# A change to a kernel

A Trainium2 kernel in raw Bass. Each change is traced through the code before it is run; then its result is given, and at the end why.

## The inputs

The reference program's inputs, by name, type and shape:

~~~text
x: float32 [3125, 256]
src: int32 [53125]
dst: int32 [53125]
edge_weight: float32 [53125]
L0_gnn_W1: float32 [256, 8, 32]
L0_gnn_a_src1: float32 [8, 32]
L0_gnn_a_dst1: float32 [8, 32]
L0_gnn_b1: float32 [256]
L0_gnn_W2: float32 [256, 1, 256]
L0_gnn_a_src2: float32 [1, 256]
L0_gnn_a_dst2: float32 [1, 256]
L0_gnn_b2: float32 [256]
L0_ffn_gate_w: float32 [256, 8]
L0_ffn_gate_b: float32 [8]
L0_ffn_W1: float32 [8, 256, 512]
L0_ffn_b1: float32 [8, 512]
L0_ffn_W2: float32 [8, 512, 256]
L0_ffn_b2: float32 [8, 256]
L1_gnn_W: float32 [256, 256]
L1_gnn_b: float32 [256]
L1_ffn_gate_w: float32 [256, 8]
L1_ffn_gate_b: float32 [8]
L1_ffn_w1: float32 [8, 256, 1024]
L1_ffn_b1: float32 [8, 1024]
L1_ffn_w2: float32 [8, 1024, 256]
L1_ffn_b2: float32 [8, 256]
~~~

## The kernel

This version passes the check below. Parts that the changes do not touch are left out, as marked.

~~~python
from contextlib import ExitStack
import numpy as np
import concourse.bass as bass
from concourse import mybir
F32 = mybir.dt.float32
BF16 = mybir.dt.bfloat16
I32 = mybir.dt.int32
U8 = mybir.dt.uint8
ALU = mybir.AluOpType
ACT = mybir.ActivationFunctionType
AX = mybir.AxisListType
P = 128
N, D = 3125, 256
NT = -(-N // P)
NP = NT * P
E = 53125
ET = 416
EP = ET * P
CH, CI = 16, 26
CL = CI * P
# ... lines 21 to 26 stand in the diff
NEG = 0.2
EXPERTS = 8
# ... lines 29 to 32 left out
ST = (2 * N - EXPERTS) // P + EXPERTS
# ... lines 34 to 36 left out
KC = D // P
# ... lines 38 to 42 left out
        self.engine, self.sem, self.count = engine, sem, 0
# ... lines 44 to 47 left out
def load_rows(sp, dst, src, count, sem):
# ... lines 49 to 51 left out
    if whole:
        sp.dma_start(dst[:, 0:whole, :], src[0:whole * P * P].rearrange("(g k e) -> k g e", k=P, e=P)).then_inc(sem, 16)
        n += 1
    left = full - whole * P
    if left:
        sp.dma_start(dst[0:left, whole, :], src[whole * P * P:full * P].rearrange("(k e) -> k e", e=P)).then_inc(sem, 16)
        n += 1
    rest = count - full * P
    if rest:
        sp.dma_start(dst[left:left + 1, whole, 0:rest], src[full * P:count].rearrange("(k e) -> k e", k=1)).then_inc(sem, 16)
        n += 1
    return n
# ... lines 64 to 69 stand in the diff
            number = self.numbers[self.at % len(self.numbers)]
            taken.append(self.nc.alloc_semaphore(f"{name}_{self.at}", num=number))
            self.at += 1
            return taken[-1]
        c.callback(lambda: self.nc.clear_and_free_semaphores(taken))
        return sem
def constants(nc, g, ctx):
    sb = lambda n, s, d=F32: ctx.enter_context(nc.sbuf_tensor(n, s, d, allow_name_mangling=True))
# ... lines 78 to 82 left out
    g.before = sb("before", [P, P])
    g.ones = sb("ones", [P, P])
    with ExitStack() as c:
        s_iota = g.semaphores(c)("s_iota")
        with nc.Block() as block:
            @block.gpsimd
            def _(pool):
                pool.iota(g.iota_row[:], [[1, P]], base=0, channel_multiplier=0, allow_small_or_imprecise_dtypes=True).then_inc(s_iota, 1)
                pool.iota(g.iota_col[:], [[0, 1]], base=0, channel_multiplier=1, allow_small_or_imprecise_dtypes=True).then_inc(s_iota, 1)
                pool.iota(g.iota25[:], [[1, 32]], base=0, channel_multiplier=0, allow_small_or_imprecise_dtypes=True).then_inc(s_iota, 1)
            @block.vector
            def _(dve):
                dve.memset(g.ones[:], 1.0)
                dve.wait_ge(s_iota, 3)
                dve.tensor_scalar(g.falling[:], g.iota25[:, 0:EXPERTS], -1.0, float(EXPERTS), ALU.mult, ALU.add)
                dve.tensor_scalar(g.ident[:], g.iota_row[:], g.iota_col[:, 0:1], None, ALU.is_equal)
                dve.tensor_scalar(g.before[:], g.iota_row[:], g.iota_col[:, 0:1], None, ALU.is_gt)
def graph_tables(nc, g, src, dst, w, ctx):
    sb = lambda n, s, d=F32: ctx.enter_context(nc.sbuf_tensor(n, s, d, allow_name_mangling=True))
    g.src_key = sb("src_key", [P, ET])
    g.dst_key = sb("dst_key", [P, ET])
    g.weight = sb("weight", [P, ET])
    g.is_last = sb("is_last", [P, ET])
    g.src_idx = sb("src_idx", [P, ET], I32)
    g.lo_dram = [nc.dram_tensor(f"lo_{n}", (EP,), BF16, kind="Internal").ap() for n in ("src", "dst")]
    with ExitStack() as c:
# ... lines 109 to 112 left out
        turned = c.enter_context(nc.psum_tensor("turned", [P, 4, 512], F32, allow_name_mangling=True))
        sem = g.semaphores(c)
        s_padded, s_rows, s_float, s_turned, s_low, s_out, s_chain = map(
# ... lines 116 to 151 left out
            def _(pe):
                pe.wait_ge(s_float, 1)
                for i in range(4):
                    for r in range(RG):
                        k = min(P, ET - r * P)
                        mm = pe.transpose(turned[:, i, r * P:r * P + k], rows_f[0:k, i, r, :], g.ident[0:k, 0:k])
                mm.then_inc(s_turned, 1)
def high_parts(nc, name, g, key, ctx):
    hot = ctx.enter_context(nc.sbuf_tensor(name, [P, ET, NT], U8))
# ... lines 161 to 166 left out
            def _(dve):
                ch = Chain(dve, s)
                ch.link(dve.tensor_copy(ki[:], key[:]))
                ch.link(dve.tensor_scalar(ki[:], ki[:], 7, None, ALU.logical_shift_right))
                ch.link(dve.tensor_copy(hi[:], ki[:]))
                dve.tensor_tensor(hot[:], hi[:].unsqueeze(2).to_broadcast([P, ET, NT]),
                                  g.iota25[:, 0:NT].unsqueeze(1).to_broadcast([P, ET, NT]), ALU.is_equal)
    return hot
def visit_tables(nc, name, g, key, ctx):
    sb = lambda n, s, d=F32: ctx.enter_context(nc.sbuf_tensor(n, s, d, allow_name_mangling=True))
    table = sb(name + "_table", [1, 2, V + SLOTS], I32)
    minus = sb(name + "_minus", [P, V])
    ends = sb(name + "_ends", [P, NT])
    with ExitStack() as c:
        tb = lambda n, s, d=F32: c.enter_context(nc.sbuf_tensor(n, s, d, allow_name_mangling=True))
# ... lines 182 to 192 left out
        sem = g.semaphores(c)
        s_part, s_total, s_vi, s_chain, s_spread, s_every = map(sem, ("s_part", "s_total", "s_vi", "s_chain", "s_spread", "s_every"))
        with nc.Block() as block:
            @block.gpsimd
            def _(pool):
                pool.iota(vi[:], [[VG, VQ]], base=0, channel_multiplier=1, allow_small_or_imprecise_dtypes=True).then_inc(s_vi, 1)
# ... lines 199 to 207 left out
            def _(dve):
# ... lines 209 to 217 left out
                start, first, last, nvis, vend, off, step = (work[:, i, :] for i in range(7))
# ... lines 219 to 241 left out
                ch.link(dve.tensor_tensor(spread[:], both[:].unsqueeze(3).to_broadcast([VG, 2, VQ, VG]),
                                          g.ident[0:VG, 0:VG].unsqueeze(1).unsqueeze(1).to_broadcast([VG, 2, VQ, VG]), ALU.mult))
                dve.sem_inc(s_spread, 1)
                ch.link(dve.memset(table[:], DUMMY))
                dve.wait_ge(s_every, 1)
                dve.tensor_scalar(table[:, 0, 0:V], everywhere[0:1, 1, 0:V], float(ET - 1), None, ALU.min)
# ... lines 248 to 254 stand in the diff
        mv = tb("mv", [P, NT, 2])
        std = tb("std", [P, NT])
        rstd = tb("rstd", [P, NT])
        turn = [c.enter_context(nc.psum_tensor(f"turn{i}", [P, KC * P], F32, allow_name_mangling=True)) for i in range(4)]
        sem = g.semaphores(c)
# ... lines 260 to 266 stand in the diff
                    dve.sem_inc(s_norm, NT)
                    return
# ... lines 269 to 287 left out
            def _(act):
# ... lines 289 to 291 left out
                for t in range(NT):
                    act.wait_ge(s_turn, t + 1)
                    act.activation(turned_out[:, :, t * P:(t + 1) * P],
                                   turn[t % 4][:].rearrange("p (k n) -> p k n", k=KC), ACT.Copy).then_inc(s_copied, 1)
            @block.tensor
            def _(pe):
                for t in range(NT):
                    pe.wait_ge(s_norm, t + 1)
                    if t >= 4:
                        pe.wait_ge(s_copied, t - 3)
# ... lines 302 to 312 stand in the diff
        wraw = tb("wraw", [P, KC, D])
        avec = tb("avec", [P, 2, D])
        prod = tb("prod_wa", [P, 2, KC, D])
        ps = [c.enter_context(nc.psum_tensor(f"proj{i}", [P, D + 2 * C], F32, allow_name_mangling=True)) for i in range(4)]
# ... lines 317 to 323 stand in the diff
                sp.dma_start(wraw[:], flat_w).then_inc(s_w, 16)
# ... lines 325 to 333 stand in the diff
                dve.wait_ge(s_w, 48 if C else 16)
                dve.tensor_copy(wcat[:, :, 0:D], wraw[:]).then_inc(s_wcat, 1)
                for i in range(2 if C else 0):
                    ch.link(dve.tensor_tensor(prod[:, i], wraw[:], avec[:, i, :].unsqueeze(1).to_broadcast([P, KC, D]), ALU.mult))
                    for k in range(KC):
                        dve.tensor_reduce(wcat[:, k, D + i * C:D + (i + 1) * C],
                                          prod[:, i, k, :].rearrange("p (h f) -> p h f", h=C), AX.X, ALU.add).then_inc(s_wcat, 1)
            @block.tensor
            def _(pe):
# ... lines 343 to 349 stand in the diff
            @block.scalar
            def _(act):
# ... lines 352 to 419 stand in the diff
                ch.link(dve.tensor_copy(rest[:], al[:].rearrange("p t s c -> p s c t")))
                for j in range(3):
                    ch.link(dve.tensor_copy(part[j][:], rest[:]))
                    if j < 2:
# ... lines 424 to 450 stand in the diff
                    select(i, 0)
                    compare(i + 1, 0)
                    select(i, 1)
                compare(BLOCKS // 2 - 1, 1)
                select(BLOCKS // 2 - 1, 0)
                select(BLOCKS // 2 - 1, 1)
            @block.tensor
# ... lines 458 to 477 stand in the diff
    with ExitStack() as c:
        tb = lambda n, s, d=F32: c.enter_context(nc.sbuf_tensor(n, s, d, allow_name_mangling=True))
        run = tb("run", [P, CL])
        d_i = run[0:R, :].bitcast(I32)
# ... lines 482 to 487 left out
        ends = tb("ends_c", [R, 4])
# ... lines 489 to 491 left out
        ps = [c.enter_context(nc.psum_tensor(f"sx{r}", [P, 4, P], F32, allow_name_mangling=True)) for r in range(4)]
        small = c.enter_context(nc.psum_tensor("small", [P, 512], F32, allow_name_mangling=True))
        sem = g.semaphores(c)
        s_pad, s_d, s_in, s_val, s_ends, s_row, s_back_row, s_back, s_run, s_out, s_most, s_logit, s_p, s_chain = map(sem, (
            "s_pad", "s_d", "s_in", "s_val", "s_ends", "s_row", "s_back_row", "s_back", "s_run", "s_out", "s_most", "s_logit", "s_p", "s_chain"))
        s_step = sem("s_step")
        by_step = ext[:].rearrange("p k x -> p (k x)")[:, 0:ET * C]
# ... lines 499 to 505 stand in the diff
                sp.dma_start(d_i[0:R - C, :], dst[0:(CH - 1) * CL].rearrange("(c n) -> c n", n=CL).unsqueeze(1).to_broadcast([CH - 1, C, CL])).then_inc(s_d, 16)
                sp.dma_start(d_i[R - C:R, 0:tail], dst[(CH - 1) * CL:E].rearrange("(o n) -> o n", o=1).to_broadcast([C, tail])).then_inc(s_d, 16)
            @block.tensor
            def _(pe):
# ... lines 510 to 525 left out
                for q in range(G4):
# ... lines 527 to 530 left out
                    mm.then_inc(s_out, 1)
            @block.scalar
            def _(act):
                act.activation(by_step.rearrange("p (i c h) -> p i c h", c=CH, h=C),
                               ae[0][:].rearrange("p (c i) h -> p i c h", i=CI), ACT.Copy).then_inc(s_step, 1)
                for q in range(G4):
                    n = min(CI, 4 * q + 4) - 4 * q
                    act.wait_ge(s_in, q + 1)
                    act.activation(val[:, 4 * q * P:(4 * q + n) * P].rearrange("r (a b) -> r a b", b=P), ps[q % 4][0:R, 0:n, :], ACT.Copy).then_inc(s_val, 1)
                for q in range(G4):
                    n = min(CI, 4 * q + 4) - 4 * q
                    act.wait_ge(s_out, q + 1)
                    act.activation(most[:].rearrange("p (c i) h -> p i c h", i=CI)[:, 4 * q:4 * q + n],
                                   ps[q % 4][:, 0:n, 0:R].rearrange("p i (c h) -> p i c h", h=C), ACT.Copy).then_inc(s_most, 1)
# ... lines 545 to 605 left out
    W = D + summed
    with ExitStack() as c:
        tb = lambda n, s, d=F32: c.enter_context(nc.sbuf_tensor(n, s, d, allow_name_mangling=True))
        idx_now = [tb(f"idx_now{u}", [P, 1], I32) for u in range(SLOTS)]
        rows = [tb(f"rows{u}", [P, D]) for u in range(SLOTS)]
        msg = [tb(f"msg{u}", [P, D + VW]) for u in range(SLOTS)]
        hot = [tb(f"hot{u}", [P, P]) for u in range(SLOTS)]
        ps = [c.enter_context(nc.psum_tensor(f"sum{u}", [P, W], F32, allow_name_mangling=True)) for u in range(SLOTS)]
        sem = g.semaphores(c)
        s_go, s_act, s_idx, s_values, s_msg, s_sum, s_acc, s_hot = map(sem, ("s_go", "s_act", "s_idx", "s_values", "s_msg", "s_sum", "s_acc", "s_hot"))
# ... lines 616 to 681 left out
def finish_attention(nc, g, acc, h, al, bias, heads, x):
    C = heads
    with ExitStack() as c:
        tb = lambda n, s, d=F32: c.enter_context(nc.sbuf_tensor(n, s, d, allow_name_mangling=True))
        b_row = tb("b_row", [P, D])
        w = tb("w_fin", [P, 7, NT, C])
        sem = g.semaphores(c)
# ... lines 689 to 693 left out
        with nc.Block() as block:
            @block.sync
            def _(sp):
                sp.dma_start(b_row[:], bias.rearrange("(o d) -> o d", o=1).to_broadcast([P, D])).then_inc(s_b, 16)
            @block.vector
            def _(dve):
# ... lines 700 to 707 left out
                dve.sem_inc(s_logit, 1)
# ... lines 709 to 714 left out
                dve.sem_inc(s_coef, 1)
# ... lines 716 to 723 left out
            def _(act):
                act.wait_ge(s_logit, 1)
                act.activation(w[:, 0:2], w[:, 0:2], ACT.Exp).then_inc(s_exp, 1)
            @block.gpsimd
            def _(pool):
                pool.wait_ge(s_coef, 1)
                pool.tensor_tensor(heads_of(h[:]), heads_of(h[:]), over(c_own), ALU.mult).then_inc(s_own, 1)
                pool.wait_ge(s_own, 1)
                pool.wait_ge(s_b, 16)
                pool.tensor_tensor(h[:], h[:], b_row[:].unsqueeze(1).to_broadcast([P, NT, D]), ALU.add).then_inc(s_own, 1)
def by_source(nc, g, hot, ends, zero_dram, ctx):
    sb = lambda n, s, d=F32: ctx.enter_context(nc.sbuf_tensor(n, s, d, allow_name_mangling=True))
    g.spot = sb("spot", [P, ET], I32)
    ZT = 8
    g.list_dram = nc.dram_tensor("list_dram", (EP, 4), F32, kind="Internal").ap()
    with ExitStack() as c:
        tb = lambda n, s, d=F32: c.enter_context(nc.sbuf_tensor(n, s, d, allow_name_mangling=True))
# ... lines 741 to 743 left out
        place = tb("place", [P, ET])
        number = tb("number", [P, ET])
        ps = c.enter_context(nc.psum_tensor("base_ps", [P, NT], F32, allow_name_mangling=True))
        sem = g.semaphores(c)
# ... lines 748 to 750 left out
        with nc.Block() as block:
            @block.sync
            def _(sp):
                sp.wait_ge(s_zero, 1)
                for r in range(0, ST, ZT):
                    sp.dma_start(zero_dram[r * P:(r + ZT) * P].rearrange("(p a) d -> p a d", p=P), zeros[:]).then_inc(s_zeroed, 16)
                sp.wait_ge(s_zeroed, 16 * (ST // ZT))
            @block.gpsimd
            def _(pool):
                pool.memset(zeros[:], 0.0).then_inc(s_zero, 1)
                pool.iota(number[:], [[P, ET]], base=0, channel_multiplier=1, allow_small_or_imprecise_dtypes=True).then_inc(s_number, 1)
            @block.tensor
            def _(pe):
                pe.wait_ge(s_total, 1)
                pe.matmul(ps[:], g.before[:], total[:], start=True, stop=True).then_inc(s_base, 1)
# ... lines 766 to 782 left out
def read_list(nc, g, ctx):
    sb = lambda n, s, d=F32: ctx.enter_context(nc.sbuf_tensor(n, s, d, allow_name_mangling=True))
    idx = sb("l_idx", [P, ET], I32)
    values = sb("l_values", [P, ET, 2])
    with ExitStack() as c:
        rows = c.enter_context(nc.sbuf_tensor("l_rows", [P, RG, P, 4], F32, allow_name_mangling=True))
        ps = c.enter_context(nc.psum_tensor("l_turned", [P, 3, 512], F32, allow_name_mangling=True))
# ... lines 790 to 792 left out
            def _(sp):
                o = g.list_dram
                sp.dma_start(rows[:, 0:3], o[0:3 * P * P].rearrange("(g k e) f -> k g e f", k=P, e=P)).then_inc(s_rows, 16)
                sp.dma_start(rows[0:ET - 3 * P, 3], o[3 * P * P:EP].rearrange("(k e) f -> k e f", e=P)).then_inc(s_rows, 16)
# ... lines 797 to 805 left out
            def _(dve):
                dve.wait_ge(s_turned, 1)
                dve.tensor_scalar(idx[:], ps[:, 0, 0:ET], float(N - 1), None, ALU.min)
                dve.tensor_copy(values[:, :, 0], ps[:, 2, 0:ET])
                dve.tensor_copy(values[:, :, 1], ps[:, 1, 0:ET])
# ... lines 811 to 814 left out
        tb = lambda n, s, d=F32: c.enter_context(nc.sbuf_tensor(n, s, d, allow_name_mangling=True))
# ... lines 816 to 818 left out
        ps = c.enter_context(nc.psum_tensor("gate_ps", [P, NT, EXPERTS], F32, allow_name_mangling=True))
        sem = g.semaphores(c)
# ... lines 821 to 824 left out
            def _(sp):
                sp.dma_start(w[:], gate_w.rearrange("(k p) e -> p k e", p=P)).then_inc(s_w, 16)
                sp.dma_start(b[:], gate_b.rearrange("(o e) -> o e", o=1).to_broadcast([P, EXPERTS])).then_inc(s_w, 16)
            @block.tensor
            def _(pe):
                pe.wait_ge(s_w, 32)
                for t in range(NT):
                    for k in range(KC):
                        mm = pe.matmul(ps[:, t, :], turned[:, k, t * P:(t + 1) * P], w[:, k, :], start=(k == 0), stop=(k == KC - 1))
                mm.then_inc(s_mm, 1)
            @block.scalar
            def _(act):
                act.wait_ge(s_logit, 1)
                act.activation(probs[:], probs[:], ACT.Exp).then_inc(s_exp, 1)
# ... lines 839 to 856 left out
        ps = c.enter_context(nc.psum_tensor("b1_ps", [P, EXPERTS * parts], F32, allow_name_mangling=True))
# ... lines 858 to 860 left out
            def _(sp):
                sp.dma_start(rows[:], b.rearrange("e (k p) -> (e k) p", p=P)).then_inc(s_rows, 16)
            @block.tensor
            def _(pe):
                pe.wait_ge(s_rows, 16)
                pe.transpose(ps[:], rows[:], g.ident[0:EXPERTS * parts, 0:EXPERTS * parts]).then_inc(s_turned, 1)
            @block.vector
            def _(dve):
                dve.wait_ge(s_turned, 1)
                dve.tensor_copy(cols[:].rearrange("p e k -> p (e k)"), ps[:])
# ... lines 871 to 878 left out
def route_top2(nc, g, probs, xn, rows_dram, W1, W2, b2, ctx):
    FC = F1 // P
    sb = lambda n, s, d=F32: ctx.enter_context(nc.sbuf_tensor(n, s, d, allow_name_mangling=True))
# ... lines 882 to 889 left out
    with ExitStack() as c:
        tb = lambda n, s, d=F32: c.enter_context(nc.sbuf_tensor(n, s, d, allow_name_mangling=True))
        hot = tb("hot_r2", [P, 2, NT, EXPERTS])
# ... lines 893 to 896 left out
        spot = tb("spot2", [P, 2, NT])
# ... lines 898 to 902 left out
        tiles = tb("tiles", [P, 3, EXPERTS])
# ... lines 904 to 906 left out
        ps = c.enter_context(nc.psum_tensor("route2_ps", [P, 2, 512], F32, allow_name_mangling=True))
        sem = g.semaphores(c)
        s_number, s_chain, s_hot, s_ranks, s_put, s_sent, s_w = map(sem, ("s_number", "s_chain", "s_hot", "s_ranks", "s_put", "s_sent", "s_w"))
        shape = [P, NT, EXPERTS]
        with nc.Block() as block:
            @block.sync
            def _(sp):
                sp.dma_start(m.w1[:].rearrange("p e k f -> p (e k) f"), W1.rearrange("e (k p) f -> p (e k) f", p=P)).then_inc(s_w, 16)
                sp.dma_start(m.b2[:], b2).then_inc(s_w, 16)
                sp.dma_start(m.w2[:].rearrange("p e k f -> p (e k) f"), W2.rearrange("e (k p) f -> p (e k) f", p=P)).then_inc(s_w, 16)
                sp.wait_ge(s_w, 48)
# ... lines 918 to 928 left out
            def _(pe):
                pe.wait_ge(s_hot, 1)
                rows = both[:].rearrange("p t e -> p (t e)")
                pe.matmul(ps[:, 0, 0:NT * EXPERTS], g.before[:], rows, start=True, stop=True)
                pe.matmul(ps[:, 1, 0:NT * EXPERTS], g.ones[:], rows, start=True, stop=True).then_inc(s_ranks, 1)
            @block.vector
            def _(dve):
# ... lines 936 to 947 left out
                dve.sem_inc(s_hot, 1)
# ... lines 949 to 953 left out
                need, upto, first = (tiles[:, i, :] for i in range(3))
# ... lines 955 to 968 left out
                for i in range(2):
# ... lines 970 to 973 left out
                    ch.link(dve.tensor_tensor(put[:, i], spot[:, i], number[:], ALU.add))
                dve.sem_inc(s_put, 1)
                ch.link(dve.tensor_tensor(past[:], slot[:].unsqueeze(2).to_broadcast([1, ST, EXPERTS]),
                                          tiles[0:1, 1, :].unsqueeze(1).to_broadcast([1, ST, EXPERTS]), ALU.is_ge))
                ch.link(dve.tensor_reduce(slot[:], past[:], AX.X, ALU.add))
                ch.link(dve.tensor_scalar(m.expert_of[:], slot[:], float(EXPERTS - 1), None, ALU.min))
# ... lines 980 to 986 stand in the diff
        tb = lambda n, s, d=F32: c.enter_context(nc.sbuf_tensor(n, s, d, allow_name_mangling=True))
        b1_all = bias_columns(nc, g, b1, FC, c)
# ... lines 989 to 999 left out
        sem = g.semaphores(c)
        s_turn, s_xt, s_now, s_up, s_hid, s_down, s_y = map(sem, ("s_turn", "s_xt", "s_now", "s_up", "s_hid", "s_down", "s_y"))
        s_xin = [sem(f"s_xin{j}") for j in range(RING_X)]
        s_st = [sem(f"s_st{j}") for j in range(2)]
        U = SLOTS
        PER = U // RING_X
        eng = mybir.EngineType
        def experts(which, i):
            _, values = nc.values_load_multi_w_load_instructions(
# ... lines 1009 to 1015 stand in the diff
                    for u in range(U):
                        sp.wait_ge(s_turn, U * i + (u + 1))
                        sp.dma_start(xin[u % RING_X][:], rows_dram[bass.ds((U * i + u) * P, P)]).then_inc(s_xin[u % RING_X], 16)
            @block.tensor
            def _(pe):
                pe.sem_inc(s_turn, RING_X)
                pe.sem_inc(s_up, 2)
                pe.sem_inc(s_down, 2)
                def turn(i, u):
                    j = u % 2
                    pe.wait_ge(s_xin[u % RING_X], 16 * PER * i + 16 * (u // RING_X + 1))
# ... lines 1027 to 1099 left out
def combine_top2(nc, g, x, m, y_dram):
    RING = 8
    with ExitStack() as c:
        tb = lambda n, s, d=F32: c.enter_context(nc.sbuf_tensor(n, s, d, allow_name_mangling=True))
        rows = [tb(f"rows_m{u}", [P, D]) for u in range(RING)]
        cw_turned = tb("cw_turned", [EXPERTS, NT, P])
        ps = [c.enter_context(nc.psum_tensor(f"ps_b{j}", [P, 512], F32, allow_name_mangling=True)) for j in range(4)]
        sem = g.semaphores(c)
# ... lines 1108 to 1134 left out
            def _(act):
                for q in range(TG):
                    n = min(NT, 4 * q + 4) - 4 * q
                    act.wait_ge(s_turn, q + 1)
                    act.activation(cw_turned[:, 4 * q:4 * q + n, :].rearrange("e t n -> e (t n)"), ps[q % 4][0:EXPERTS, 0:n * P], ACT.Copy).then_inc(s_turned, 1)
# ... lines 1140 to 1157 left out
            def _(sp):
                sp.dma_start(b_row[:], bias.rearrange("(o d) -> o d", o=1).to_broadcast([P, D])).then_inc(s_b, 16)
            @block.gpsimd
            def _(pool):
                pool.wait_ge(s_b, 16)
                pool.tensor_tensor(acc[:, 0:NT, :], acc[:, 0:NT, :], b_row[:].unsqueeze(1).to_broadcast([P, NT, D]), ALU.add).then_inc(s_sum, 1)
            @block.vector
            def _(dve):
                dve.wait_ge(s_sum, 1)
                dve.tensor_tensor(x[:], x[:], acc[:, 0:NT, :], ALU.add)
def route(nc, g, probs, xn, rows_dram, ctx):
    sb = lambda n, s, d=F32: ctx.enter_context(nc.sbuf_tensor(n, s, d, allow_name_mangling=True))
# ... lines 1170 to 1172 left out
        tb = lambda n, s, d=F32: c.enter_context(nc.sbuf_tensor(n, s, d, allow_name_mangling=True))
        hot = tb("hot_r", [P, NT, EXPERTS])
# ... lines 1175 to 1179 left out
        ps = c.enter_context(nc.psum_tensor("route_ps", [P, 2, 512], F32, allow_name_mangling=True))
        sem = g.semaphores(c)
        s_number, s_chain, s_hot, s_ranks, s_put, s_sent = map(sem, ("s_number", "s_chain", "s_hot", "s_ranks", "s_put", "s_sent"))
        best, spare, number, valid, place, expert, kept, spot = (w[:, i] for i in range(8))
# ... lines 1184 to 1194 left out
            def _(pe):
                pe.wait_ge(s_hot, 1)
                rows = hot[:].rearrange("p t e -> p (t e)")
                pe.matmul(ps[:, 0, 0:NT * EXPERTS], g.before[:], rows, start=True, stop=True)
                pe.matmul(ps[:, 1, 0:NT * EXPERTS], g.ones[:], rows, start=True, stop=True).then_inc(s_ranks, 1)
# ... lines 1200 to 1236 left out
        tb = lambda n, s, d=F32: c.enter_context(nc.sbuf_tensor(n, s, d, allow_name_mangling=True))
# ... lines 1238 to 1249 left out
        sem = g.semaphores(c)
        s_act, s_turn, s_turned, s_h, s_hid, s_y, s_out_y = map(sem, ("s_act", "s_turn", "s_turned", "s_h", "s_hid", "s_y", "s_out_y"))
# ... lines 1252 to 1318 left out
def combine(nc, g, x, y_dram, take, factor, out):
    RING = 8
    TOP = 3.4028234e38
    with ExitStack() as c:
        tb = lambda n, s, d=F32: c.enter_context(nc.sbuf_tensor(n, s, d, allow_name_mangling=True))
# ... lines 1324 to 1326 left out
        sem = g.semaphores(c)
        s_fill, s_chain, s_x, s_out = map(sem, ("s_fill", "s_chain", "s_x", "s_out"))
        s_rows = [sem(f"s_rows{u}") for u in range(RING)]
        with nc.Block() as block:
            @block.gpsimd
            def _(pool):
                for t in range(NT):
                    if t >= RING:
                        pool.wait_ge(s_x, t - RING + 1)
                    pool.indirect_dma_start(out=rows[t % RING][:], out_offset=None, in_=y_dram,
                                            in_offset=bass.IndirectOffsetOnAxis(ap=take[:, t:t + 1], axis=0)).then_inc(s_rows[t % RING], 16)
            @block.vector
            def _(dve):
# ... lines 1340 to 1343 left out
                for t in range(NT):
                    r, m = rows[t % RING], odd[t % 2]
                    dve.wait_ge(s_rows[t % RING], 16 * (t // RING + 1))
# ... lines 1347 to 1354 left out
            def _(sp):
                for t in range(NT):
                    n = min(P, N - t * P)
                    sp.wait_ge(s_x, t + 1)
                    sp.dma_start(out[t * P:t * P + n], x[0:n, t, :]).then_inc(s_out, 16)
                sp.wait_ge(s_out, 16 * NT)
def load_nodes(nc, g, x, x_dram):
    with ExitStack() as c:
        s_pad, s_x = map(g.semaphores(c), ("s_pad", "s_x"))
        with nc.Block() as block:
            @block.vector
            def _(dve):
                dve.memset(x[:, NT - 1, :], 0.0).then_inc(s_pad, 1)
            @block.sync
            def _(sp):
                full = (NT - 1) * P
                sp.dma_start(x[:, 0:NT - 1, :], x_dram[0:full].rearrange("(t p) d -> p t d", p=P)).then_inc(s_x, 16)
# ... lines 1372 to 1393 stand in the diff
    return acc
def build(nc, x, src, dst, edge_weight, L0_gnn_W1, L0_gnn_a_src1, L0_gnn_a_dst1, L0_gnn_b1, L0_gnn_W2, L0_gnn_a_src2,
          L0_gnn_a_dst2, L0_gnn_b2, L0_ffn_gate_w, L0_ffn_gate_b, L0_ffn_W1, L0_ffn_b1, L0_ffn_W2, L0_ffn_b2, L1_gnn_W,
          L1_gnn_b, L1_ffn_gate_w, L1_ffn_gate_b, L1_ffn_w1, L1_ffn_b1, L1_ffn_w2, L1_ffn_b2, out, stop=99, probe=None):
    g = Graph(nc)
    rows_dram = nc.dram_tensor("rows_dram", (ST * P + NP + P, D), F32, kind="Internal").ap()
    y_dram = nc.dram_tensor("y_dram", (ST * P, D), F32, kind="Internal").ap()
    with ExitStack() as keep:
        constants(nc, g, keep)
        xs = keep.enter_context(nc.sbuf_tensor("x_nodes", [P, NT, D], F32))
        load_nodes(nc, g, xs, x)
        graph_tables(nc, g, src, dst, edge_weight, keep)
        to_dst, minus_dst, _ = visit_tables(nc, "by_dst", g, g.dst_key, keep)
        to_src, minus_src, ends = visit_tables(nc, "by_src", g, g.src_key, keep)
        with ExitStack() as graph:
            hot_src = high_parts(nc, "hot_src", g, g.src_key, graph)
            by_source(nc, g, hot_src, ends, rows_dram, graph)
# ... lines 1411 to 1421 stand in the diff
        with ExitStack() as left:
            xn = left.enter_context(nc.sbuf_tensor("ffn0_xn", [P, NT, D], F32))
            with ExitStack() as inner:
                turned = inner.enter_context(nc.sbuf_tensor("ffn0_turned", [P, KC, NP], F32))
# ... lines 1426 to 1432 stand in the diff
        with ExitStack() as left:
            l_idx, l_values = read_list(nc, g, left)
            with ExitStack() as right:
                with ExitStack() as inner:
# ... lines 1437 to 1443 stand in the diff
        if stop == 4:
            probe(nc, xs[:]); return
        with ExitStack() as left:
            xn = left.enter_context(nc.sbuf_tensor("ffn1_xn", [P, NT, D], F32))
            turned = left.enter_context(nc.sbuf_tensor("ffn1_turned", [P, KC, NP], F32))
            normalise(nc, g, xs, xn, turned)
# ... lines 1450 to 1474 left out
~~~

## The check

Each version is built for the chip and then run in the instruction-level simulator with its race detector on. The run must end, and the outputs must be finite and agree with the reference within bounds. A version can fail by a data race, a semaphore race, a deadlock, NaN or inf, wrong values, a read of memory that it has not written, or a refusal by the build. The simulator fills memory that was never written with NaN and refuses most reads of bytes that still belong to an earlier tile.

## Change 1, to the kernel above

~~~diff
--- before.py
+++ after.py
@@ -21,6 +21,7 @@
 SLOTS = 8
 VG, VQ = 110, 4
 V = VG * VQ
+GROUP = 8
 LAG = 2
 DUMMY = NT
 HEADS, HF = 8, 32
@@ -64,6 +65,7 @@
 class Graph:
     def __init__(self, nc):
         self.nc, self.numbers, self.at = nc, list(nc.free_semaphores), 0
+        self.sent = 0
     def semaphores(self, c):
         taken = []
         def sem(name):
@@ -248,7 +250,7 @@
                 dve.tensor_copy(table[:, 1, LAG:LAG + V], everywhere[0:1, 0, 0:V])
                 dve.tensor_scalar(minus[:], everywhere[:, 0, 0:V], -float(P), None, ALU.mult)
     return table, minus, ends
-def normalise(nc, g, x, out, turned_out):
+def normalise(nc, g, x, out, turned_out, send_pairs=0):
     with ExitStack() as c:
         tb = lambda n, s, d=F32: c.enter_context(nc.sbuf_tensor(n, s, d, allow_name_mangling=True))
         stats = tb("stats", [P, NT, 6])
@@ -260,7 +262,11 @@
         s_var, s_eps, s_std, s_norm, s_turn, s_copied, s_chain = map(
             sem, ("s_var", "s_eps", "s_std", "s_norm", "s_turn", "s_copied", "s_chain"))
         norm = x if out is None else out
-        with nc.Block() as block:
+        send = list_sender(nc, g, c, send_pairs)
+        with nc.Block() as block:
+            @block.gpsimd
+            def _(pool):
+                send(pool)
             @block.vector
             def _(dve):
                 if out is None:
@@ -302,11 +308,12 @@
                     for k in range(KC):
                         mm = pe.transpose(turn[t % 4][:, k * P:(k + 1) * P], norm[:, t, k * P:(k + 1) * P], g.ident[:])
                     mm.then_inc(s_turn, 1)
-def project(nc, g, name, turned, W, attention, heads, ctx):
+def project(nc, g, name, turned, W, attention, heads, send_pairs, ctx):
     C = heads if attention else 0
     h = ctx.enter_context(nc.sbuf_tensor(name + "_h", [P, NT, D], F32, side="right"))
     al = ctx.enter_context(nc.sbuf_tensor(name + "_al", [P, NT, 2, max(C, 1)], F32, side="right"))
     table = nc.dram_tensor(name + "_table_dram", (NP, D), F32, kind="Internal").ap()
+    al_dram = nc.dram_tensor(name + "_al_dram", (NP, C), F32, kind="Internal").ap() if C > 1 else None
     with ExitStack() as c:
         tb = lambda n, s, d=F32: c.enter_context(nc.sbuf_tensor(n, s, d, allow_name_mangling=True))
         wcat = tb("wcat", [P, KC, D + 2 * C])
@@ -317,7 +324,12 @@
         sem = g.semaphores(c)
         s_w, s_chain, s_wcat, s_mm, s_h, s_out = map(sem, ("s_w", "s_chain", "s_wcat", "s_mm", "s_h", "s_out"))
         CHUNK = 5
-        with nc.Block() as block:
+        PER = 2 if C else 1
+        send = list_sender(nc, g, c, send_pairs)
+        with nc.Block() as block:
+            @block.gpsimd
+            def _(pool):
+                send(pool)
             @block.sync
             def _(sp):
                 flat_w = W.rearrange("(k p) h f -> p k (h f)", p=P) if len(W.shape) == 3 else W.rearrange("(k p) n -> p k n", p=P)
@@ -325,9 +337,11 @@
                 for i, a in enumerate(attention or ()):
                     sp.dma_start(avec[:, i, :], a.rearrange("(o h) f -> o (h f)", o=1).to_broadcast([P, D])).then_inc(s_w, 16)
                 for j in range(0, NT, CHUNK):
-                    sp.wait_ge(s_h, j + CHUNK)
+                    sp.wait_ge(s_h, PER * (j + CHUNK))
                     sp.dma_start(table[j * P:(j + CHUNK) * P].rearrange("(t p) d -> p t d", p=P), h[:, j:j + CHUNK, :]).then_inc(s_out, 16)
-                sp.wait_ge(s_out, 16 * (NT // CHUNK))
+                if C > 1:
+                    sp.dma_start(al_dram.rearrange("(t p) c -> p t c", p=P), al[:, :, 0, :]).then_inc(s_out, 16)
+                sp.wait_ge(s_out, 16 * (NT // CHUNK + (C > 1)))
             @block.vector
             def _(dve):
                 ch = Chain(dve, s_chain)
@@ -343,7 +357,7 @@
                 pe.wait_ge(s_wcat, 1 + 2 * KC if C else 1)
                 for t in range(NT):
                     if t >= 4:
-                        pe.wait_ge(s_h, t - 3)
+                        pe.wait_ge(s_h, PER * (t - 3))
                     for k in range(KC):
                         mm = pe.matmul(ps[t % 4][:], turned[:, k, t * P:(t + 1) * P], wcat[:, k, :], start=(k == 0), stop=(k == KC - 1))
                     mm.then_inc(s_mm, 1)
@@ -352,68 +366,114 @@
                 for t in range(NT):
                     act.wait_ge(s_mm, t + 1)
                     if C:
-                        act.activation(al[:, t].rearrange("p s c -> p (s c)"), ps[t % 4][:, D:], ACT.Copy)
+                        act.activation(al[:, t].rearrange("p s c -> p (s c)"), ps[t % 4][:, D:], ACT.Copy).then_inc(s_h, 1)
                     act.activation(h[:, t, :], ps[t % 4][:, 0:D], ACT.Copy).then_inc(s_h, 1)
-    return h, al, table
-def expand(nc, g, name, al, hots, heads, send_list, ctx):
-    GROUP = 8
+    return h, al, table, al_dram
+def list_sender(nc, g, c, pairs):
+    first, g.sent = g.sent, g.sent + pairs
+    if not pairs:
+        return lambda pool: None
+    sem = g.semaphores(c)
+    tb = lambda n, s, d=F32: c.enter_context(nc.sbuf_tensor(n, s, d, allow_name_mangling=True))
+    spot_now = [tb(f"spot_now{j}", [P, GROUP], I32) for j in range(2)]
+    load_now = [tb(f"load_now{j}", [P, GROUP, 4]) for j in range(2)]
+    s_staged, s_send = map(sem, ("s_staged", "s_send"))
+    s_sent = [sem("s_sent0"), sem("s_sent1")]
+    def send(pool):
+        for j in range(2):
+            pool.memset(load_now[j][:], 0.0).then_inc(s_staged, 1)
+        pool.wait_ge(s_staged, 2)
+        def pair(i, peeled):
+            for j in range(2):
+                if not peeled:
+                    pool.wait_ge(s_sent[j], 16 * GROUP * i)
+                tiles = bass.ds((2 * first + j) * GROUP + 2 * GROUP * i, GROUP)
+                pool.tensor_copy(spot_now[j][:], g.spot[:, tiles]).then_inc(s_staged, 1)
+                for f, values in enumerate((g.dst_key, g.src_key, g.weight)):
+                    pool.tensor_copy(load_now[j][:, :, f], values[:, tiles]).then_inc(s_staged, 1)
+                pool.wait_ge(s_staged, 8 * i + (4 * j + 6))
+                pool.sem_inc(s_send, 1)
+                for u in range(GROUP):
+                    pool.indirect_dma_start(out=g.list_dram, out_offset=bass.IndirectOffsetOnAxis(ap=spot_now[j][:, u:u + 1], axis=0),
+                                            in_=load_now[j][:, u, :], in_offset=None).then_inc(s_sent[j], 16)
+        pair(0, True)
+        if pairs > 1:
+            with pool.Fori(1, pairs) as i:
+                pair(i, False)
+        for j in range(2):
+            pool.wait_ge(s_sent[j], 16 * GROUP * pairs)
+    return send
+def expand(nc, g, name, al, al_dram, hots, heads, send_pairs, ctx):
     C = heads
     BT = 16
     TB = 2 if C > 1 else BT
-    NB = BT // TB
+    G = 8 if C > 1 else 0
+    BY_PE = (BT - G, BT)
+    NB0 = BY_PE[0] // TB
+    NB = NB0 + BY_PE[1] // TB
     RING = 4
     ae = [ctx.enter_context(nc.sbuf_tensor(f"{name}_ae{s}", [P, ET, C], F32)) for s in range(2)]
     with ExitStack() as c:
         tb = lambda n, s, d=F32: c.enter_context(nc.sbuf_tensor(n, s, d, allow_name_mangling=True))
         rest = tb("rest", [P, 2, C, NT])
         part = [tb(f"part{j}", [P, 2, C, NT], BF16) for j in range(3)]
-        lo_rows = [[tb(f"lo_rows{s}{j}", [P, BT * P], BF16) for j in range(2)] for s in range(2)]
-        hot_lo = [[tb(f"hot_lo{s}{j}", [P, BT * P], BF16) for j in range(2)] for s in range(2)]
+        lo_rows = [[tb(f"lo_rows{s}{j}", [P, BY_PE[s] * P], BF16) for j in range(2)] for s in range(2)]
+        hot_lo = [[tb(f"hot_lo{s}{j}", [P, BY_PE[s] * P], BF16) for j in range(2)] for s in range(2)]
         sel = [tb(f"sel{r}", [P, TB, C, NT]) for r in range(RING)]
         ps = [c.enter_context(nc.psum_tensor(f"picked{r}", [P, TB, C, NT], F32, allow_name_mangling=True)) for r in range(RING)]
         sem = g.semaphores(c)
         s_chain, s_parts, s_hot, s_bank, s_sel, s_red = map(sem, ("s_chain", "s_parts", "s_hot", "s_bank", "s_sel", "s_red"))
         s_lo = [[sem(f"s_lo{s}{j}") for j in range(2)] for s in range(2)]
         BLOCKS = ET // BT
-        if send_list:
-            spot_now = [tb(f"spot_now{j}", [P, GROUP], I32) for j in range(2)]
-            load_now = [tb(f"load_now{j}", [P, GROUP, 4]) for j in range(2)]
-            s_staged, s_go = map(sem, ("s_staged", "s_go"))
-            s_sent = [sem("s_sent0"), sem("s_sent1")]
+        side = lambda b: int(b >= NB0)
+        send = list_sender(nc, g, c, send_pairs)
+        if G:
+            idx_now = [tb(f"idx_now{j}", [P, G], I32) for j in range(2)]
+            got = [tb(f"got{j}", [P, G, C]) for j in range(2)]
+            s_idx, s_go, s_act, s_placed = map(sem, ("s_idx", "s_go", "s_act", "s_placed"))
+            s_got = [sem("s_got0"), sem("s_got1")]
         with nc.Block() as block:
             @block.gpsimd
             def _(pool):
-                if not send_list:
+                if G:
+                    with pool.Fori(0, BLOCKS // 2) as i:
+                        for j in range(2):
+                            pool.wait_ge(s_idx, 2 * i + (j + 1))
+                            pool.wait_ge(s_placed, 2 * i + (j + 1))
+                            pool.sem_inc(s_go, 1)
+                            for u in range(G):
+                                pool.indirect_dma_start(out=got[j][:, u, :], out_offset=None, in_=al_dram,
+                                                        in_offset=bass.IndirectOffsetOnAxis(ap=idx_now[j][:, u:u + 1], axis=0)).then_inc(s_got[j], 16)
+                send(pool)
+            @block.scalar
+            def _(act):
+                if not G:
                     return
-                for j in range(2):
-                    pool.memset(load_now[j][:], 0.0).then_inc(s_staged, 1)
-                pool.wait_ge(s_staged, 2)
-                def send(i, peeled):
-                    for j in range(2):
-                        if not peeled:
-                            pool.wait_ge(s_sent[j], 16 * GROUP * i)
-                        pool.tensor_copy(spot_now[j][:], g.spot[:, bass.ds((2 * i + j) * GROUP, GROUP)]).then_inc(s_staged, 1)
-                        for f, values in enumerate((g.dst_key, g.src_key, g.weight)):
-                            pool.tensor_copy(load_now[j][:, :, f], values[:, bass.ds((2 * i + j) * GROUP, GROUP)]).then_inc(s_staged, 1)
-                        pool.wait_ge(s_staged, 8 * i + (4 * j + 6))
-                        pool.sem_inc(s_go, 1)
-                        for u in range(GROUP):
-                            pool.indirect_dma_start(out=g.list_dram, out_offset=bass.IndirectOffsetOnAxis(ap=spot_now[j][:, u:u + 1], axis=0),
-                                                    in_=load_now[j][:, u, :], in_offset=None).then_inc(s_sent[j], 16)
-                send(0, True)
-                with pool.Fori(1, ET // (2 * GROUP)) as i:
-                    send(i, False)
-                for j in range(2):
-                    pool.wait_ge(s_sent[j], 16 * GROUP * (ET // (2 * GROUP)))
+                act.sem_inc(s_placed, 2)
+                def indices(i, j):
+                    act.sem_inc(s_act, 1)
+                    act.activation(idx_now[j][:], g.src_idx[:, bass.ds((2 * i + j) * BT + BT - G, G)], ACT.Copy).then_inc(s_idx, 1)
+                def place(i, j):
+                    act.wait_ge(s_got[j], 16 * G * i + 16 * G)
+                    act.sem_inc(s_act, 1)
+                    act.activation(ae[0][:, bass.ds((2 * i + j) * BT + BT - G, G), :], got[j][:], ACT.Copy).then_inc(s_placed, 1)
+                indices(0, 0)
+                with act.Fori(0, BLOCKS // 2 - 1) as i:
+                    indices(i, 1)
+                    place(i, 0)
+                    indices(i + 1, 0)
+                    place(i, 1)
+                indices(BLOCKS // 2 - 1, 1)
+                place(BLOCKS // 2 - 1, 0)
+                place(BLOCKS // 2 - 1, 1)
             @block.sync
             def _(sp):
                 with sp.Fori(0, BLOCKS // 2) as i:
                     for j in range(2):
                         for s in range(2):
-                            n = 2 * i + j
                             sp.wait_ge(s_hot, 4 * i + (2 * j + s + 1))
-                            sp.dma_start(lo_rows[s][j][:], g.lo_dram[s].rearrange("(o n) -> o n", o=1)[:, bass.ds(n * (BT * P), BT * P)]
-                                         .to_broadcast([P, BT * P])).then_inc(s_lo[s][j], 16)
+                            sp.dma_start(lo_rows[s][j][:], g.lo_dram[s].rearrange("(o n) -> o n", o=1)[:, bass.ds((2 * i + j) * (BT * P), BY_PE[s] * P)]
+                                         .to_broadcast([P, BY_PE[s] * P])).then_inc(s_lo[s][j], 16)
             @block.vector
             def _(dve):
                 ch = Chain(dve, s_chain)
@@ -424,27 +484,27 @@
                         ch.link(dve.tensor_tensor(rest[:], rest[:], part[j][:], ALU.subtract))
                 dve.sem_inc(s_parts, 1)
                 dve.sem_inc(s_hot, 4)
-                dve.sem_inc(s_bank, 4 * NB)
+                dve.sem_inc(s_bank, 2 * NB)
                 dve.sem_inc(s_sel, RING)
                 dve.sem_inc(s_red, RING)
                 def compare(i, j):
                     for s in range(2):
                         dve.wait_ge(s_lo[s][j], 16 * i + 16)
-                        dve.wait_ge(s_bank, 4 * NB * i + (2 * NB * j + NB * (s + 1)))
+                        dve.wait_ge(s_bank, 2 * NB * i + (NB * j + (NB0, NB)[s]))
                         dve.tensor_scalar(hot_lo[s][j][:], lo_rows[s][j][:], g.iota_col[:, 0:1], None, ALU.is_equal).then_inc(s_hot, 1)
                 def select(i, j):
-                    tile = lambda b: bass.ds((2 * i + j) * BT + (b % NB) * TB, TB)
-                    for b in range(2 * NB + 1):
-                        at = 2 * NB * j + b
-                        if b < 2 * NB:
-                            dve.wait_ge(s_bank, 4 * NB * i + (at + 1 + 4 * NB))
-                            dve.wait_ge(s_red, 4 * NB * i + (at + 1))
+                    tiles = lambda b: bass.ds((2 * i + j) * BT + (b - NB0 * side(b)) * TB, TB)
+                    for b in range(NB + 1):
+                        at = NB * j + b
+                        if b < NB:
+                            dve.wait_ge(s_bank, 2 * NB * i + (at + 1 + 2 * NB))
+                            dve.wait_ge(s_red, 2 * NB * i + (at + 1))
                             dve.tensor_tensor(sel[at % RING][:], ps[at % RING][:],
-                                              hots[b // NB][:, tile(b), :].unsqueeze(2).to_broadcast([P, TB, C, NT]),
+                                              hots[side(b)][:, tiles(b), :].unsqueeze(2).to_broadcast([P, TB, C, NT]),
                                               ALU.mult).then_inc(s_sel, 1)
                         if b >= 1:
-                            dve.wait_ge(s_sel, 4 * NB * i + (at + RING))
-                            dve.tensor_reduce(ae[(b - 1) // NB][:, tile(b - 1), :], sel[(at - 1) % RING][:], AX.X, ALU.add).then_inc(s_red, 1)
+                            dve.wait_ge(s_sel, 2 * NB * i + (at + RING))
+                            dve.tensor_reduce(ae[side(b - 1)][:, tiles(b - 1), :], sel[(at - 1) % RING][:], AX.X, ALU.add).then_inc(s_red, 1)
                 compare(0, 0)
                 with dve.Fori(0, BLOCKS // 2 - 1) as i:
                     compare(i, 1)
@@ -458,20 +518,20 @@
             def _(pe):
                 pe.wait_ge(s_parts, 1)
                 with pe.Fori(0, BLOCKS // 2) as i:
-                    for at in range(4 * NB):
-                        j, b = at // (2 * NB), at % (2 * NB)
-                        s, r = b // NB, at % RING
-                        if b % NB == 0:
+                    for at in range(2 * NB):
+                        j, b, r = at // NB, at % NB, at % RING
+                        s = side(b)
+                        if b in (0, NB0):
                             pe.wait_ge(s_hot, 4 * i + (2 * j + s + 5))
-                        pe.wait_ge(s_sel, 4 * NB * i + (at + 1))
+                        pe.wait_ge(s_sel, 2 * NB * i + (at + 1))
                         for k in range(TB):
-                            tile = (b % NB) * TB + k
+                            tile = (b - NB0 * s) * TB + k
                             for n in range(3):
                                 mm = pe.matmul(ps[r][:, k].rearrange("p c t -> p (c t)"), hot_lo[s][j][:, tile * P:(tile + 1) * P],
                                                part[n][:, s].rearrange("p c t -> p (c t)"), start=(n == 0), stop=(n == 2))
                         mm.then_inc(s_bank, 1)
     return ae
-def edge_softmax(nc, g, name, ae, dst, heads, ctx):
+def edge_softmax(nc, g, name, ae, dst, heads, send_pairs, ctx):
     C = heads
     R = CH * C
     ext = ctx.enter_context(nc.sbuf_tensor(name + "_ext", [P, ET, 2 * C + 2], F32, side="right"))
@@ -499,7 +559,11 @@
         G4 = -(-CI // 4)
         tail = E - (CH - 1) * CL
         ids = g.ident
-        with nc.Block() as block:
+        send = list_sender(nc, g, c, send_pairs)
+        with nc.Block() as block:
+            @block.gpsimd
+            def _(pool):
+                send(pool)
             @block.sync
             def _(sp):
                 sp.wait_ge(s_pad, 1)
@@ -980,7 +1044,7 @@
     return m
 class Mixture:
     pass
-def expert_tiles(nc, g, m, rows_dram, y_dram, b1):
+def expert_tiles(nc, g, m, rows_dram, y_dram, b1, send_pairs):
     FC = F1 // P
     RING_X = 4
     with ExitStack() as c:
@@ -1009,7 +1073,11 @@
                 m.expert_of[0:1, bass.ds(i * U, U)], engines=(which,), min_val=0, max_val=EXPERTS - 1,
                 skip_runtime_bounds_check_because="the table's values are clamped where it is made")
             return values
-        with nc.Block() as block:
+        send = list_sender(nc, g, c, send_pairs)
+        with nc.Block() as block:
+            @block.gpsimd
+            def _(pool):
+                send(pool)
             @block.sync
             def _(sp):
                 with sp.Fori(0, ST // U) as i:
@@ -1372,22 +1440,22 @@
                 sp.wait_ge(s_pad, 1)
                 sp.dma_start(x[0:N - full, NT - 1, :], x_dram[full:N]).then_inc(s_x, 16)
                 sp.wait_ge(s_x, 32)
-def attention_layer(nc, g, name, turned_from, x_in, weights, heads, dst, hots, visits, x_out, send_list, ctx):
+def attention_layer(nc, g, name, turned_from, x_in, weights, heads, dst, hots, visits, x_out, pairs, ctx):
     W, a_src, a_dst, bias = weights
     C = heads
     with ExitStack() as left:
         turned = left.enter_context(nc.sbuf_tensor(name + "_turned", [P, KC, NP], F32))
         if turned_from == "norm":
             with nc.sbuf_tensor(name + "_xn", [P, NT, D], F32) as xn:
-                normalise(nc, g, x_in, xn, turned)
+                normalise(nc, g, x_in, xn, turned, pairs[0])
         else:
-            normalise(nc, g, x_in, None, turned)
+            normalise(nc, g, x_in, None, turned, pairs[0])
         if turned_from != "norm":
             ctx.close()
-        h, al, table = project(nc, g, name, turned, W, (a_src, a_dst), C, ctx)
+        h, al, table, al_dram = project(nc, g, name, turned, W, (a_src, a_dst), C, pairs[1], ctx)
     with ExitStack() as left:
-        ae = expand(nc, g, name, al, hots, C, send_list, left)
-        ext = edge_softmax(nc, g, name, ae, dst, C, ctx)
+        ae = expand(nc, g, name, al, al_dram, hots, C, pairs[2], left)
+        ext = edge_softmax(nc, g, name, ae, dst, C, pairs[3], ctx)
     acc = ctx.enter_context(nc.sbuf_tensor(name + "_acc", [P, NT + 1, D + 2 * C + 1], F32, side="right"))
     aggregate(nc, g, name, table, g.src_idx, visits, ext, C, 2 * C + 1, acc)
     finish_attention(nc, g, acc, h, al, bias, C, x_out)
@@ -1411,11 +1479,11 @@
             hot_dst = high_parts(nc, "hot_dst", g, g.dst_key, graph)
             right = ExitStack()
             acc = attention_layer(nc, g, "gat1", "norm", xs, (L0_gnn_W1, L0_gnn_a_src1, L0_gnn_a_dst1, L0_gnn_b1), HEADS,
-                                  dst, (hot_src, hot_dst), (to_dst, minus_dst), None, True, right)
+                                  dst, (hot_src, hot_dst), (to_dst, minus_dst), None, (1, 1, 0, 4), right)
             if stop == 1:
                 probe(nc, acc[:, 0:NT, 0:D]); right.close(); return
             attention_layer(nc, g, "gat2", "sums", acc[:, 0:NT, 0:D], (L0_gnn_W2, L0_gnn_a_src2, L0_gnn_a_dst2, L0_gnn_b2), 1,
-                            dst, (hot_src, hot_dst), (to_dst, minus_dst), xs, False, right)
+                            dst, (hot_src, hot_dst), (to_dst, minus_dst), xs, (1, 1, 5, 2), right)
             right.close()
             if stop == 2:
                 probe(nc, xs[:]); return
@@ -1426,7 +1494,7 @@
                 normalise(nc, g, xs, xn, turned)
                 probs = gate(nc, g, "ffn0", turned, L0_ffn_gate_w, L0_ffn_gate_b, inner)
                 mix = route_top2(nc, g, probs, xn, rows_dram, L0_ffn_W1, L0_ffn_W2, L0_ffn_b2, inner)
-                expert_tiles(nc, g, mix, rows_dram, y_dram, L0_ffn_b1)
+                expert_tiles(nc, g, mix, rows_dram, y_dram, L0_ffn_b1, ET // (2 * GROUP) - g.sent)
                 combine_top2(nc, g, xs, mix, y_dram)
         if stop == 3:
             probe(nc, xs[:]); return
@@ -1437,7 +1505,7 @@
                     turned = inner.enter_context(nc.sbuf_tensor("gcn_turned", [P, KC, NP], F32))
                     with nc.sbuf_tensor("gcn_xn", [P, NT, D], F32) as xn:
                         normalise(nc, g, xs, xn, turned)
-                    _, _, table = project(nc, g, "gcn", turned, L1_gnn_W, None, 1, right)
+                    _, _, table, _ = project(nc, g, "gcn", turned, L1_gnn_W, None, 1, 0, right)
                 acc = right.enter_context(nc.sbuf_tensor("gcn_acc", [P, NT + 1, D], F32, side="right"))
                 aggregate(nc, g, "gcn", table, l_idx, (to_src, minus_src), l_values, 1, 0, acc)
                 add_sums(nc, g, xs, acc, L1_gnn_b)
~~~

### Trace

**Step 1, the hunks in order.**
- `GROUP = 8` becomes global, and `Graph` gets `self.sent = 0`.
- `normalise` gets `send_pairs` and a Pool body `send(pool)`.
- `project` gets `send_pairs`, `al_dram` (NP, C), `PER`, an `s_h` increment on the `al` copy, and one more store counted in `s_out`.
- `list_sender` is new: `spot_now`, `load_now`, `s_staged`, `s_send`, `s_sent0/1`. It reads `g.spot`, `g.dst_key`, `g.src_key`, `g.weight` and writes `g.list_dram`.
- `expand` gets `G`, `BY_PE`, `NB0`, `idx_now`, `got`, `s_idx`, `s_go`, `s_act`, `s_placed`, `s_got0/1`. The counts change from 4*NB to 2*NB.
- `edge_softmax` and `expert_tiles` get a Pool body with `send`.
- `attention_layer` takes `pairs`. `build` passes (1, 1, 0, 4), (1, 1, 5, 2), then `ET // (2 * GROUP) - g.sent`. gcn `project` gets 0.

**Step 2, `project`.** For C = 8, ACT issues the `al` copy and then the `h` copy, each adding 1 to `s_h`. After tile t the count is 2(t+1).
- PE at t = 4 waits for 2, so both reads of `ps[0]` are done. At t = 24 it waits for 42, so tile 20 is done.
- SP waits for 10, 20, ..., 50. The `al_dram` store follows the wait for 50, so all of `al` is written. The final wait is 16*(5+1) = 96, matching six stores.
- gat2 has C = 1: `al_dram` is None and the wait is 80. gcn has C = 0, one increment per tile and PER = 1.

These counts agree.

**Step 3, `expand` ring counts for gat1.** C = 8, G = 8, TB = 2, NB0 = 4, NB = 4 + 8 = 12, so 2*NB = 24. Since 24 % 4 = 0, the ring index stays fixed across trips.
- PE at i = 0, at = 0 waits for `s_hot` 5 (preset 4 plus compare s = 0) and `s_sel` 1 (preset 4). At b = 4 it waits for `s_hot` 6. For j = 1 it waits for 7 and 8. At i = 12, at = 0 it waits for `s_hot` 53 and `s_sel` 289: 285 products done, indices 0 to 284, and the bank's last user was 284.
- `compare(i, j)` waits for `24 i + 12 j + 4` or `+ 12`. Less the preset of 24, this means the previous trip's blocks of that side are finished before `hot_lo` is rewritten.
- `select` waits for `s_bank` 24i + at + 25: at + 1 banks beyond the preset. The reduce wait `at + RING` means at products done, including index at - 1. `s_red` at + 1 frees `sel` of at - 4.
- Side 0 takes tiles 16n to 16n+7, side 1 takes 16n to 16n+15. The DMA lengths are 8*128 and 16*128, and the matmul tile index stays at 7 or 15 at most.

A PSUM tile is 2*8*25 = 400 fp32, inside one bank. For gat2, NB0 = 1, NB = 2, 2*NB = 4: the ring again closes, and 16*25 = 400.

**Step 4, can the gather side of `expand` race or lock?**
- ACT issues `indices(0,0)`, then per trip `indices(i,1)`, `place(i,0)`, `indices(i+1,0)`, `place(i,1)`.
- Pool for (0,0) waits for `s_idx` 1 and `s_placed` 1 (preset 2), then issues eight DMAs: `s_got0` = 128. `place(0,0)` waits for 128. Pool for (1,0) waits for `s_placed` 3, which is `place(0,0)` done, so `got[0]` is free.
- `idx_now[0]` is rewritten only after `place(i,0)` was issued behind its wait for all eight DMAs.
- Last: i = 12, `place(12,1)` waits for 128*13 = 1664, which Pool supplies.

Only one batch is in flight per `s_got[j]`, and the waits are for full multiples, as the Trainium skill's DMA page requires. `ae[0]` from ACT covers tiles 16n+8 to 16n+15, disjoint from DVE's. `al_dram` is filled and waited for inside `project`. The index values stay below 2^24, exact through ACT's fp32. No failure appears here.

**Step 5, `list_sender` counts.** Two memsets give `s_staged` = 2. Each half adds 4: for i = 0 the waits are 6 and 10; for i = 1 they are 14 and 18. `8 * i + (4 * j + 6)` gives the same. `s_sent[j]` before pair i is 128*i, all earlier DMAs of that buffer. The final wait is 128*pairs. Every staging buffer is read only after its writes and refilled only after its DMAs.

**Step 6, which tiles are sent?** gat1: 1+1+0+4 = 6 pairs, `g.sent` = 6. gat2: 1+1+5+2 = 9, `g.sent` = 15. `expert_tiles` gets 26 - 15 = 11, first = 15, tiles 240 to 415. The sum is 26 and no tile is missed or doubled.

**Step 7, do the sender's sources live in every phase that now sends?** `src_key`, `dst_key` and `weight` come from `graph_tables(..., keep)`, which lives to the end. `g.spot` is made in `by_source`, whose `sb` is `ctx.enter_context(nc.sbuf_tensor(...))`, by `g.spot = sb("spot", [P, ET], I32)`. The call is `by_source(nc, g, hot_src, ends, rows_dram, graph)`, so its owner is `graph`.

All attention calls stand inside `with ExitStack() as graph:`, at twelve spaces, so their nine sender calls are sound. The next `with ExitStack() as left:` stands at eight spaces: `graph` has been closed there, and `spot` released. `expert_tiles(nc, g, mix, rows_dram, y_dram, L0_ffn_b1, ...)` is in that block. In the old code the whole list was sent in gat1's `expand`, inside `graph`.

**Step 8, what stands in those bytes?** Assuming left-side allocation is a stack, `graph` starts at the end of `keep`: `hot_src` is 416*25 = 10400 bytes, then `spot` at 10400 to 12064. The new `left` block starts at the same place with `ffn0_xn`, 25*256*4 = 25600 bytes, which covers it. `spot` columns 240 to 415 are then fp32 words 2840 to 3015 of `xn`: t = 11, d = 24 to 199, written by `normalise`.

`pool.tensor_copy(spot_now[j][:], g.spot[:, tiles])` reads them as int32. A normalised value near 1.0 has bits near 0x3F800000, about 1.07e9; a negative one gives a negative integer. `list_dram` has EP = 53248 rows. The scatter with `IndirectOffsetOnAxis(ap=spot_now...)` takes these values as row numbers, so it points far outside. This happens in the peeled pair already and does not depend on timing.

Even if the placement differed, the tensor no longer owns its bytes.

**Step 9, is it a race instead?** `xn` was written in an earlier block, and the printed `expert_tiles` lines do not write it. The fault is the wrong owner of the bytes, not an unordered pair.

**Step 10, remaining places.** gcn `project` unpacks four values and passes 0 pairs. Zero pairs return before any semaphore is taken. Extra space per sending phase is 2*32 + 2*128 = 320 bytes, and gat1's `expand` shrinks by 8192 bytes for `lo_rows`/`hot_lo`.

**Step 11, weighing.** Semaphore counts, rings and tile partition all hold. The certain fault is the read of `g.spot` in `expert_tiles` after `graph` closed: another tile's data, used as row numbers out of bounds. A builder refusal of a released tensor is less likely, and wrong values would come later. The forecast is a failure by a read of another tile's bytes or an access out of bounds.

Verdict before the run: it reads memory that it has not written, or goes out of bounds (chance of passing: 4 in 100).

### Result

The version read memory that it had not written, or went out of bounds.

~~~text
RuntimeError: Attempt to read data for sbuf tensor spot_509 (id: 50) accessed memory that's potentially conflicting with
  - ffn0_xn (line 1491, 
~~~

## Trying a fix

Step 7 found this fault. The message confirms it: `spot_509` (id 50) is the tensor read, and its bytes now conflict with `ffn0_xn`, made at line 1491; the text is cut there. A repair must keep `g.spot` allocated until `expert_tiles` has sent its last pair.

~~~diff
--- before.py
+++ after.py
@@ -798,5 +798,4 @@
 def by_source(nc, g, hot, ends, zero_dram, ctx):
     sb = lambda n, s, d=F32: ctx.enter_context(nc.sbuf_tensor(n, s, d, allow_name_mangling=True))
-    g.spot = sb("spot", [P, ET], I32)
     ZT = 8
     g.list_dram = nc.dram_tensor("list_dram", (EP, 4), F32, kind="Internal").ap()
@@ -1474,4 +1473,6 @@
         to_dst, minus_dst, _ = visit_tables(nc, "by_dst", g, g.dst_key, keep)
         to_src, minus_src, ends = visit_tables(nc, "by_src", g, g.src_key, keep)
+        lists = keep.enter_context(ExitStack())
+        g.spot = lists.enter_context(nc.sbuf_tensor("spot", [P, ET], I32, allow_name_mangling=True))
         with ExitStack() as graph:
             hot_src = high_parts(nc, "hot_src", g, g.src_key, graph)
@@ -1497,4 +1498,5 @@
                 expert_tiles(nc, g, mix, rows_dram, y_dram, L0_ffn_b1, ET // (2 * GROUP) - g.sent)
                 combine_top2(nc, g, xs, mix, y_dram)
+        lists.close()
         if stop == 3:
             probe(nc, xs[:]); return
~~~

`spot` is allocated below `hot_src` and outlives `graph`, so `ffn0_xn` starts above it and all 26 pairs read their own rows. It is released after the `left` block, in stack order. The graph phases hold the same total; the first mixture phase holds 1664 more bytes per partition, which likely fits. The remaining risk is that space, or a fault in the later pairs that the early stop hid. Chance of passing: 86 in 100.

The patched version passed the check.

The run confirms that `spot`, owned by `lists`, fits and serves the pairs in `expert_tiles`; it was not run on a chip. The patch cures the fault and gives up no overlap, only 1664 bytes per partition for longer. "The graph phases hold the same total" is false for the first `high_parts` call, which formerly ran before `spot` existed. "must" is too strong: sending all pairs inside `graph` would also serve, at the cost of part of the change.

## Why change 1 failed

The deciding rule, that a tensor's bytes are free once its context exits, comes from the code's stacks and the message. The same allocation was safe before the change because gat1's `expand`, inside `graph`, sent the whole list.

A chip would be harmed too (not run): activation bits would serve as row numbers of a scatter with no bound in the call, and the entries for tiles 240 to 415 would not be sent to their own rows.

The trace in hindsight. The forecast was right, by the true cause. Step 7 decided it; step 6 supplied the tiles. Recounted: 10400 + 960 = 11360 bytes, word 2840, up to word 3015, inside the 25600 bytes that step 8 gives. The waits 42, 53, 289 and 1664, the 320 bytes and the 8192 bytes also hold. One count in step 7 is false: it speaks of nine sender calls, but each of the two attention layers calls `list_sender` four times, which makes eight, and gat1's `expand` passes 0 pairs, so seven of them send. The finding that these calls stand inside `graph` is not touched by it. Step 8 assumed stack placement from the left side; the message bears out the overlap, though not the exact offsets. The doubt in step 11 about a builder refusal is settled, since the build went through. The scatter described in step 8 was never reached: the checker stopped at the read before it. The patched version passed with all of the change's sender calls kept.

To carry over. When work is deferred to a later phase of a raw kernel, list every tensor the moved code reads or writes and check that the `ExitStack` owning each is still open at the new call site.
